# A change to a kernel

A Trainium2 kernel in Tile for eight cores. Each change is traced through the code before it is run; then its result is given, and at the end why.

## The inputs

From the reference program:

~~~python
kernel_name = 'mk_macaron_d1_jaxref_r8_aba1bb'
~~~

The reference program's inputs, by name, type and shape, before any split over the cores:

~~~text
L0_attn_x: bfloat16 [16, 256, 128]
L0_attn_w_q: bfloat16 [16, 128, 64]
L0_attn_w_k: bfloat16 [16, 128, 64]
L0_attn_w_v: bfloat16 [16, 128, 64]
L0_attn_w_o: bfloat16 [1024, 128]
L0_ffn_gate_weight: bfloat16 [8, 128]
L0_ffn_ln_gamma: bfloat16 [128]
L0_ffn_ln_beta: bfloat16 [128]
L0_ffn_wi: bfloat16 [8, 128, 512]
L0_ffn_wo: bfloat16 [8, 512, 128]
L0_ffn_conf_w1: bfloat16 [64, 128]
L0_ffn_conf_b1: bfloat16 [64]
L0_ffn_conf_w2: bfloat16 [1, 64]
L0_ffn_conf_b2: bfloat16 [1]
L0_ffn_comp_w: bfloat16 [1, 128]
L0_ffn_comp_b: bfloat16 [1]
~~~

## The kernel

This version passes the check below.

~~~python
import concourse.bass as bass
import concourse.tile as tile
from concourse import mybir
from concourse.masks import make_identity
F32 = mybir.dt.float32
BF = mybir.dt.bfloat16
F16 = mybir.dt.float16
ALU = mybir.AluOpType
ACTF = mybir.ActivationFunctionType
AX = mybir.AxisListType
EPS = 1e-5
NE = 8
CAP = 256
NSLOT = 1024
LIM = 128
RLO, RHI = 1e-30, 1e30
I32 = mybir.dt.int32
ALL = [list(range(8))]
def input_shard_spec():
    return {"L0_attn_x": (("core_a", "core_b", "hbm"), None, None)}
def kernel(tc, ins, outs):
    nc = tc.nc
    ins = {k: v[tuple(slice(None) for _ in v.shape)] for k, v in ins.items()}
    outs = [o[tuple(slice(None) for _ in o.shape)] for o in outs]
    V, S, T, G = nc.vector, nc.scalar, nc.tensor, nc.gpsimd
    with (
        tc.sbuf_pool(name="cst", bufs=1) as cst,
        tc.sbuf_pool(name="wk", bufs=1) as wk,
        tc.sbuf_pool(name="rot", bufs=2) as rot,
        tc.psum_pool(name="pa", bufs=2) as pa,
        tc.psum_pool(name="pb", bufs=4) as pb,
        tc.manual_schedule(engines={mybir.EngineType.PE, mybir.EngineType.Activation, mybir.EngineType.DVE}),
    ):
        def psA(dtype=F32, w=1024):
            return pa.tile([128, w], dtype, name="psA", tag="psA")
        def psB(dtype=F32, w=512):
            return pb.tile([128, w], dtype, name="psB", tag="psB")
        X = wk.tile([128, 4, 128], BF, name="X")
        gw = cst.tile([10, 128], BF, name="gw")
        nc.sync.dma_start(out=X[:].rearrange("p (b r) h -> p b r h", b=2),
                          in_=ins["L0_attn_x"].rearrange("b (p r) h -> p b r h", r=2))
        nc.scalar.dma_start(out=gw[0:8, :], in_=ins["L0_ffn_gate_weight"])
        nc.scalar.dma_start(out=gw[8:9, :], in_=ins["L0_ffn_ln_gamma"].rearrange("(o h) -> o h", o=1))
        nc.sync.dma_start(out=gw[9:10, :], in_=ins["L0_ffn_ln_beta"].rearrange("(o h) -> o h", o=1))
        WI = cst.tile([128, NE, 512], BF, name="WI")
        WO = cst.tile([128, NE, 4, 128], BF, name="WO")
        nc.sync.dma_start(out=WI[:], in_=ins["L0_ffn_wi"].rearrange("e h i -> h e i"))
        nc.sync.dma_start(out=WO[:], in_=ins["L0_ffn_wo"].rearrange("e (p c) h -> p e c h", c=4))
        WQ = cst.tile([128, 16, 64], BF, name="WQ")
        WK = cst.tile([128, 16, 64], BF, name="WK")
        WV = cst.tile([128, 16, 64], BF, name="WV")
        WP = cst.tile([128, 8, 128], BF, name="WP")
        nc.sync.dma_start(out=WQ[:], in_=ins["L0_attn_w_q"].rearrange("h d k -> d h k"))
        nc.sync.dma_start(out=WK[:], in_=ins["L0_attn_w_k"].rearrange("h d k -> d h k"))
        nc.sync.dma_start(out=WV[:], in_=ins["L0_attn_w_v"].rearrange("h d k -> d h k"))
        nc.sync.dma_start(out=WP[:], in_=ins["L0_attn_w_o"].rearrange("(c p) d -> p c d", p=128))
        WIv = WI[:].rearrange("h e (i c) -> h e i c", c=4)
        S.preload_act_table_set("natural_log_exp_and_others")
        ones = cst.tile([128, 512], BF, name="ones")
        V.memset(ones[:], 1.0)
        eps1 = cst.tile([128, 1], F32, name="eps1")
        V.memset(eps1[:], EPS)
        eps2 = cst.tile([128, 1], F32, name="eps2")
        V.memset(eps2[:], EPS * EPS)
        idb = cst.tile([128, 128], BF, name="idb")
        make_identity(nc, idb[:])
        tie = cst.tile([128, NE], F32, name="tie")
        G.iota(tie[:], pattern=[[1, NE]], base=0, channel_multiplier=0, allow_small_or_imprecise_dtypes=True)
        us = cst.tile([128, 128], BF, name="us")
        G.affine_select(out=us[:], in_=ones[:, 0:128], pattern=[[1, 128]], compare_op=ALU.is_gt, fill=0.0,
                        base=0, channel_multiplier=-1)
        ui = cst.tile([128, 128], BF, name="ui")
        G.affine_select(out=ui[:], in_=ones[:, 0:128], pattern=[[1, 128]], compare_op=ALU.is_ge, fill=0.0,
                        base=0, channel_multiplier=-1)
        class Moe:
            pass
        def warm(n, w=512):
            p = psB()
            for _ in range(n):
                T.matmul(p[:, 0:w], ones[:, 0:128], ones[:, 0:w], start=True, stop=True)
        def m_new(x, nm):
            M = Moe()
            M.x, M.nm = x, nm
            for f in ("st", "mv", "r", "nb", "xn", "xnT", "mx", "oh", "d", "rk", "slot", "base", "gk", "pl", "pr", "wt"):
                setattr(M, f, {})
            return M
        def tl(M, f, b, shape, dt=F32):
            if b in getattr(M, f):
                return getattr(M, f)[b]
            t = wk.tile(shape, dt, name=f"{M.nm}{f}{b}")
            getattr(M, f)[b] = t
            return t
        def m_stat(M, b, i):
            if i == 0:
                tl(M, "st", b, [128, 2, 6])
                tl(M, "mv", b, [128, 2, 2])
            V.bn_stats(out=M.st[b][:, i, :], in_=M.x[b][:, i, :])
            if i == 1:
                for k in range(2):
                    V.bn_aggr(out=M.mv[b][:, k, :], in_=M.st[b][:, k, :])
        def m_rs(M, b, two=True):
            w = 4 if two else 2
            a = wk.tile([128, w], F32, name=f"{M.nm}a{b}")
            if two:
                S.activation(a[:, 2:4], M.mv[b][:, :, 1], ACTF.Ln, scale=1.0 + EPS, bias=eps2[:])
            S.activation(a[:, 0:2], M.mv[b][:, :, 1], ACTF.Ln, bias=eps1[:])
            r = tl(M, "r", b, [128, w])
            S.activation(r[:], a[:], ACTF.Exp, scale=-0.5)
        def m_xn(M, b, engines):
            r, mv = M.r[b], M.mv[b]
            w = 2 if r.shape[1] == 4 else 0
            xn = tl(M, "xn", b, [128, 2, 128], BF)
            if "S" in engines:
                nb = tl(M, "nb", b, [128, 2])
                V.scalar_tensor_tensor(out=nb[:], in0=mv[:, :, 0], scalar=-1.0, in1=r[:, w:w + 2], op0=ALU.mult,
                                       op1=ALU.mult)
            for i in range(2):
                if engines[i] == "S":
                    S.activation(xn[:, i, :], M.x[b][:, i, :], ACTF.Identity, scale=r[:, w + i:w + i + 1],
                                 bias=nb[:, i:i + 1])
                else:
                    (V if engines[i] == "V" else G).tensor_scalar(
                        out=xn[:, i, :], in0=M.x[b][:, i, :], scalar1=mv[:, i, 0:1], scalar2=r[:, w + i:w + i + 1],
                        op0=ALU.subtract, op1=ALU.mult)
        def m_tr(M, b):
            pt = psB(BF, 1024)
            for i in range(2):
                T.transpose(pt[:, i * 128:(i + 1) * 128], M.xn[b][:, i, :], idb[:])
            xnT = tl(M, "xnT", b, [128, 256], BF)
            V.tensor_copy(xnT[:], pt[:, 0:256])
        def mm(o, l, rr, st=False, last=False):
            T.matmul(o, l, rr, start=st, stop=last, skip_group_check=True)
        def m_logit(M, b):
            pl = M.pl[b] = psB()
            for i, g in enumerate((bh, bl)):
                mm(pl[:, 0:16], ones[:, 0:128], g[:].rearrange("p j e -> p (j e)"), st=i == 0)
            for i in range(2):
                for g in (gh, gl):
                    mm(pl[:, 8 * i:8 * i + 8], M.xnT[b][:, i * 128:(i + 1) * 128], g[:], last=g is gl)
        def b8(t2):
            return t2.unsqueeze(2).to_broadcast([128, 2, 8])
        def be(t8):
            return t8.unsqueeze(1).to_broadcast([128, 2, 8])
        def m_top(M, b):
            L = M.pl[b][:, 0:16].rearrange("p (j e) -> p j e", j=2)
            mx = tl(M, "mx", b, [128, 2])
            V.tensor_reduce(out=mx[:], in_=L, axis=AX.X, op=ALU.max)
            oh = tl(M, "oh", b, [128, 2, 8], BF)
            V.tensor_tensor(out=oh[:], in0=L, in1=b8(mx[:]), op=ALU.is_ge)
            d = tl(M, "d", b, [128, 2, 8])
            V.tensor_tensor(out=d[:], in0=L, in1=b8(mx[:]), op=ALU.subtract)
        def m_rank(M, b):
            pr = M.pr[b] = psB()
            oh = M.oh[b]
            f = oh[:].rearrange("p j e -> p (j e)")
            mm(pr[:, 0:16], us[:], f, st=True)
            mm(pr[:, 0:8], us[:], oh[:, 1, :])
            mm(pr[:, 8:16], ui[:], oh[:, 0, :], last=b == 0)
            if b == 1:
                for q in range(2):
                    mm(pr[:, 0:16].rearrange("p (j e) -> p j e", j=2), ones[:, 0:128], be(M.oh[0][:, q, :]))
                for q in range(4):
                    mm(pr[:, 16:24], ones[:, 0:128], M.oh[q // 2][:, q % 2, :], last=q == 3)
        def m_slot(M, b):
            prv = M.pr[b][:, 0:16].rearrange("p (j e) -> p j e", j=2)
            ok = wk.tile([128, 2, 8], F32, name=f"{M.nm}ok{b}")
            V.scalar_tensor_tensor(out=ok[:], in0=prv, scalar=float(LIM), in1=M.oh[b][:], op0=ALU.is_lt, op1=ALU.mult)
            sl = wk.tile([128, 2, 8], F32, name=f"{M.nm}sl{b}")
            V.tensor_tensor(out=sl[:], in0=prv, in1=be(ebase[:]), op=ALU.add)
            V.tensor_tensor(out=sl[:], in0=sl[:], in1=ok[:], op=ALU.mult)
            slot = tl(M, "slot", b, [128, 2])
            V.tensor_reduce(out=slot[:], in_=sl[:], axis=AX.X, op=ALU.add)
            rk = tl(M, "rk", b, [128, 2, 8])
            V.tensor_copy(rk[:], prv)
        def m_base(M, b):
            hr = wk.tile([128, 2, 2], F32, name=f"{M.nm}hr{b}")
            G.tensor_scalar(out=hr[:, 0, :], in0=M.r[b][:, 0:2], scalar1=0.5, scalar2=1.0, op0=ALU.mult, op1=ALU.add)
            G.tensor_tensor(out=hr[:, 1, :], in0=M.mv[b][:, :, 0], in1=M.r[b][:, 0:2], op=ALU.mult)
            G.tensor_scalar(out=hr[:, 1, :], in0=hr[:, 1, :], scalar1=-0.5, scalar2=None, op0=ALU.mult)
            base = tl(M, "base", b, [128, 2, 128])
            for i in range(2):
                G.tensor_scalar(out=base[:, i, :], in0=M.x[b][:, i, :], scalar1=hr[:, 0, i:i + 1],
                                scalar2=hr[:, 1, i:i + 1], op0=ALU.mult, op1=ALU.add)
        def m_dsel(M, hf, j):
            V.tensor_scalar(out=M.D[:, hf, j, :], in0=iota[:, hf * 512:(hf + 1) * 512],
                            scalar1=M.slot[j // 2][:, j % 2:j % 2 + 1], scalar2=None, op0=ALU.is_equal)
        def second(M):
            r2 = wk.tile([128, 4, 8], F32, name="o_r2", tag="o_r2")
            for b in range(2):
                rb = r2[:, 2 * b:2 * b + 2, :]
                V.tensor_scalar(out=rb, in0=M.rk[b][:], scalar1=float(LIM - 1), scalar2=0.0, op0=ALU.subtract,
                                op1=ALU.max)
                V.tensor_tensor(out=rb, in0=rb, in1=M.oh[b][:], op=ALU.mult)
            with tc.For_i(0, NE, 1) as e:
                s2 = wk.tile([128, 4], F32, name="o_s2", tag="o_s2")
                V.tensor_copy(s2[:], r2[:, :, bass.ds(e, 1)].rearrange("p j o -> p (j o)"))
                D2 = wk.tile([128, 4, 128], BF, name="o_D2", tag="o_D2")
                p2 = psB()
                c2 = psB(BF, 1024)
                for j in range(4):
                    V.tensor_scalar(out=D2[:, j, :], in0=iota[:, 0:128], scalar1=s2[:, j:j + 1], scalar2=None,
                                    op0=ALU.is_equal)
                    T.matmul(p2[:, 0:128], M.xn[j // 2][:, j % 2, :], D2[:, j, :], start=j == 0, stop=j == 3)
                for j in range(4):
                    T.transpose(c2[:, j * 128:(j + 1) * 128], D2[:, j, :], idb[:])
                C2 = wk.tile([128, 512], BF, name="o_C2", tag="o_C2")
                V.tensor_copy(C2[:], c2[:, 0:512])
                X2 = wk.tile([128, 128], BF, name="o_X2", tag="o_X2")
                V.tensor_scalar(out=X2[:], in0=p2[:, 0:128], scalar1=gam, scalar2=bet, op0=ALU.mult, op1=ALU.add)
                wi2 = wk.tile([128, 512], BF, name="o_wi", tag="o_wi")
                V.tensor_copy(wi2[:], WI[:, bass.ds(e, 1), :].rearrange("h o i -> h (o i)"))
                wo2 = wk.tile([128, 4, 128], BF, name="o_wo", tag="o_wo")
                V.tensor_copy(wo2[:], WO[:, bass.ds(e, 1), :, :].rearrange("p o c h -> p (o c) h"))
                wi2v = wi2[:].rearrange("h (i c) -> h i c", c=4)
                h2 = psA()
                for c in range(4):
                    T.matmul(h2[:, c * 128:(c + 1) * 128], wi2v[:, :, c], X2[:], start=True, stop=True)
                H2 = wk.tile([128, 4, 128], BF, name="o_H2", tag="o_H2")
                S.activation(H2[:].rearrange("p c t -> p (c t)"), h2[:, 0:512], ACTF.Gelu)
                o2 = psB()
                for c in range(4):
                    T.matmul(o2[:, 0:128], H2[:, c, :], wo2[:, c, :], start=c == 0, stop=c == 3)
                e2 = wk.tile([128, 128], BF, name="o_e2", tag="o_e2")
                V.tensor_copy(e2[:], o2[:, 0:128])
                q2 = psA()
                for j in range(4):
                    T.matmul(q2[:, j * 128:(j + 1) * 128], C2[:, j * 128:(j + 1) * 128], e2[:], start=True, stop=True)
                for j in range(4):
                    V.scalar_tensor_tensor(out=M.base[j // 2][:, j % 2, :], in0=q2[:, j * 128:(j + 1) * 128],
                                           scalar=M.gk[j // 2][:, j % 2:j % 2 + 1], in1=M.base[j // 2][:, j % 2, :], op0=ALU.mult, op1=ALU.add)
        def m_alloc(M):
            M.D = wk.tile([128, 2, 4, 512], BF, name="D", tag="D")
            M.XT = wk.tile([128, NSLOT], BF, name="XT", tag="XT")
            M.C = wk.tile([128, NE, 512], BF, name="C", tag="C")
        def m_main(M, emit, done, pre=None, last=False):
            nm = M.nm
            D, XT, C = M.D, M.XT, M.C
            cnt = wk.tile([128, 8], F32, name=nm + "cnt")
            S.copy(cnt[:], M.pr[1][:, 16:24])
            every = wk.tile([128, 8, 8], F32, name=nm + "every")
            with tc.collective(replica_groups=ALL, shared_outs=[every[:]], sems=1) as cc:
                (rs,) = cc.sems
                cc.remote_dma_broadcast_einops(every[:], cnt[:], remote_sem=rs, repeat="R p e -> S p R e")
                cc.wait_inc(rs, 16, acquire=[every[:]])
            for b in range(2):
                S.activation(M.d[b][:], M.d[b][:], ACTF.Exp)
            S.preload_act_table(ACTF.Gelu)
            s16 = wk.tile([128, 4], F16, name=nm + "s16")
            for b in range(2):
                S.copy(s16[:, 2 * b:2 * b + 2], M.slot[b][:])
            pds = [psB(), psB()]
            def disp(hf, j):
                T.matmul(pds[hf][:], M.xn[j // 2][:, j % 2, :], D[:, hf, j, :], start=j == 0, stop=j == 3)
            phs, eos, pos = {}, {}, {}
            def ffn1(k):
                ph = phs[k] = psA()
                for a in range(2):
                    e = 2 * k + a
                    for c in range(4):
                        o = a * 512 + c * 128
                        T.matmul(ph[:, o:o + 128], WIv[:, e, :, c], XT[:, e * 128:(e + 1) * 128],
                                 start=True, stop=True)
            Hs = {}
            def gelu(k):
                H = Hs[k] = rot.tile([128, 2, 4, 128], BF, name="H")
                S.activation(H[:].rearrange("p a c t -> p (a c t)"), phs[k][:], ACTF.Gelu)
            def ffn2(k):
                po = pos[k] = psB()
                for a in range(2):
                    for c in range(4):
                        T.matmul(po[:, a * 128:(a + 1) * 128], Hs[k][:, a, c, :], WO[:, 2 * k + a, c, :],
                                 start=c == 0, stop=c == 3)
            def evac(k):
                eo = eos[k] = rot.tile([128, 256], BF, name="eo")
                V.tensor_copy(eo[:], pos[k][:, 0:256])
            def onehots(k):
                for e in (2 * k, 2 * k + 1):
                    V.tensor_scalar(out=C[:, e, :], in0=bc[:], scalar1=pidx[:, e:e + 1], scalar2=None, op0=ALU.is_equal)
            for j in range(4):
                if (0, j) not in done:
                    m_dsel(M, 0, j)
            for j in range(4):
                disp(0, j)
            S.activation(XT[:, 0:512], pds[0][:], ACTF.Identity, scale=gam, bias=bet)
            for j in range(4):
                if (1, j) not in done:
                    m_dsel(M, 1, j)
            for j in range(4):
                disp(1, j)
            V.tensor_scalar(out=XT[:, 512:1024], in0=pds[1][:], scalar1=gam, scalar2=bet, op0=ALU.mult, op1=ALU.add)
            pbc = psB(F16, 1024)
            for j in range(4):
                T.transpose(pbc[:, j * 128:(j + 1) * 128], s16[:, j:j + 1].to_broadcast([128, 128]), id16[:])
            bc = wk.tile([128, 512], F16, name=nm + "bc")
            V.tensor_copy(bc[:], pbc[:, 0:512])
            if pre:
                pre()
            ffn1(0)
            gelu(0)
            ffn1(1)
            gelu(1)
            onehots(0)
            m_base(M, 0)
            m_base(M, 1)
            ffn2(0)
            ffn1(2)
            gelu(2)
            evac(0)
            onehots(1)
            pc = psB()
            def comb(k):
                for a in range(2):
                    for j in range(4):
                        T.matmul(pc[:, j * 128:(j + 1) * 128], C[:, 2 * k + a, j * 128:(j + 1) * 128],
                                 eos[k][:, a * 128:(a + 1) * 128], start=(k == 0 and a == 0 and j == 0),
                                 stop=(k == 3 and a == 1), skip_group_check=True)
            ffn2(1)
            ffn1(3)
            gelu(3)
            comb(0)
            evac(1)
            onehots(2)
            sm = wk.tile([128, 4], F32, name=nm + "sm")
            off = wk.tile([128, 8], F32, name=nm + "off")
            em = wk.tile([128, 8, 8], F32, name=nm + "em")
            V.tensor_tensor(out=em[:], in0=every[:].rearrange("p r e -> p e r"),
                            in1=mask[:].unsqueeze(1).to_broadcast([128, 8, 8]), op=ALU.mult)
            for b in range(2):
                V.tensor_reduce(out=sm[:, 2 * b:2 * b + 2], in_=M.d[b][:], axis=AX.X, op=ALU.add)
            V.tensor_reduce(out=off[:], in_=em[:], axis=AX.X, op=ALU.add)
            wt = wk.tile([128, 4], F32, name=nm + "wt")
            V.reciprocal(wt[:], sm[:])
            ffn2(2)
            comb(1)
            evac(2)
            grs = {}
            for b in range(2):
                gr = grs[b] = wk.tile([128, 2, 8], F32, name=f"{nm}gr{b}")
                V.tensor_tensor(out=gr[:], in0=M.rk[b][:], in1=be(off[:]), op=ALU.add)
            cm = wk.tile([128, 1], F32, name=nm + "cm")
            V.tensor_reduce(out=cm[:], in_=cnt[:], axis=AX.X, op=ALU.max)
            for b in range(2):
                V.scalar_tensor_tensor(out=grs[b][:], in0=grs[b][:], scalar=float(CAP), in1=M.oh[b][:],
                                       op0=ALU.is_lt, op1=ALU.mult)
            onehots(3)
            for b in range(2):
                gk = tl(M, "gk", b, [128, 2])
                V.tensor_reduce(out=gk[:], in_=grs[b][:], axis=AX.X, op=ALU.add)
            flag = wk.tile([128, 1], I32, name=nm + "flag")
            V.tensor_scalar(out=flag[:], in0=cm[:], scalar1=float(LIM), scalar2=None, op0=ALU.is_gt)
            for b in range(2):
                V.scalar_tensor_tensor(out=M.gk[b][:], in0=M.gk[b][:], scalar=0.5, in1=wt[:, 2 * b:2 * b + 2],
                                       op0=ALU.mult, op1=ALU.mult)
            ffn2(3)
            comb(2)
            evac(3)
            comb(3)
            more = nc.values_load(flag[0:1, 0:1], min_val=0, max_val=1)
            with tc.If(more > 0):
                second(M)
            if not last:
                S.preload_act_table_set("natural_log_exp_and_others")
            for j in range(4):
                emit(j, pc[:, j * 128:(j + 1) * 128], M.gk[j // 2][:, j % 2:j % 2 + 1], M.base[j // 2][:, j % 2, :])
        M1 = m_new([X[:, 0:2, :], X[:, 2:4, :]], "m1")
        for j in range(4):
            m_stat(M1, j // 2, j % 2)
        pgw = psB(BF, 1024)
        T.transpose(pgw[:, 0:10], gw[:], idb[0:10, 0:10])
        gate10 = cst.tile([128, 10], F32, name="gate10")
        S.copy(gate10[:], pgw[:, 0:10])
        gate, gam, bet = gate10[:, 0:8], gate10[:, 8:9], gate10[:, 9:10]
        gg = cst.tile([128, 8], F32, name="gg")
        G.tensor_scalar(out=gg[:], in0=gate, scalar1=gam, scalar2=None, op0=ALU.mult)
        gh = cst.tile([128, 8], BF, name="gh")
        gl = cst.tile([128, 8], BF, name="gl")
        G.tensor_copy(gh[:], gg[:])
        G.tensor_tensor(out=gl[:], in0=gg[:], in1=gh[:], op=ALU.subtract)
        bg = cst.tile([128, 8], F32, name="bg")
        G.tensor_scalar(out=bg[:], in0=gate, scalar1=bet, scalar2=None, op0=ALU.mult)
        G.tensor_scalar(out=tie[:], in0=tie[:], scalar1=-(2.0 ** -24), scalar2=None, op0=ALU.mult)
        G.tensor_tensor(out=bg[:], in0=bg[:], in1=tie[:], op=ALU.add)
        bh = cst.tile([128, 2, 8], BF, name="bh")
        bl = cst.tile([128, 2, 8], BF, name="bl")
        bgb = bg[:].unsqueeze(1).to_broadcast([128, 2, 8])
        G.tensor_copy(bh[:], bgb)
        G.tensor_tensor(out=bl[:], in0=bgb, in1=bh[:], op=ALU.subtract)
        m_rs(M1, 0)
        m_rs(M1, 1)
        ebase = cst.tile([128, NE], F32, name="ebase")
        G.iota(ebase[:], pattern=[[128, NE]], base=1, channel_multiplier=0, allow_small_or_imprecise_dtypes=True)
        iota = cst.tile([128, NSLOT], F16, name="iota")
        G.iota(iota[:], pattern=[[1, NSLOT]], base=1, channel_multiplier=0, allow_small_or_imprecise_dtypes=True)
        id16 = cst.tile([128, 128], F16, name="id16")
        G.tensor_copy(id16[:], idb[:])
        pidx = cst.tile([128, NE], F32, name="pidx")
        G.iota(pidx[:], pattern=[[128, NE]], base=1, channel_multiplier=1, allow_small_or_imprecise_dtypes=True)
        mtab = cst.tile([128, 8, 8], F32, name="mtab")
        G.memset(mtab[:], 1.0)
        G.affine_select(out=mtab[:], in_=mtab[:], pattern=[[1, 8], [-1, 8]], compare_op=ALU.is_gt, fill=0.0,
                        base=0, channel_multiplier=0)
        vaug = wk.tile([128, 4, 16, 65], BF, name="vaug")
        G.memset(vaug[:, :, :, 64:65], 1.0)
        m_xn(M1, 0, "VS")
        m_xn(M1, 1, "VS")
        warm(6)
        m_tr(M1, 0)
        m_tr(M1, 1)
        warm(1)
        m_logit(M1, 0)
        m_logit(M1, 1)
        m_top(M1, 0)
        m_top(M1, 1)
        warm(1)
        m_rank(M1, 0)
        m_rank(M1, 1)
        warm(3)
        m_slot(M1, 0)
        m_slot(M1, 1)
        m_alloc(M1)
        pid = V.partition_id()
        mask = cst.tile([128, 8], F32, name="mask")
        x1 = [wk.tile([128, 2, 128], F32, name=f"x1{b}") for b in range(2)]
        A = m_new(x1, "at")
        def emit1(j, pcj, wkj, basej):
            b, i = divmod(j, 2)
            V.scalar_tensor_tensor(out=x1[b][:, i, :], in0=pcj, scalar=wkj, in1=basej, op0=ALU.mult, op1=ALU.add)
            m_stat(A, b, i)
            if i == 1:
                m_rs(A, b, two=False)
        m_main(M1, emit1, (), pre=lambda: V.tensor_copy(
            mask[:], mtab[:, bass.ds(pid, 1), :].rearrange("p a r -> p (a r)")))
        base2 = {}
        x2 = [wk.tile([128, 2, 128], F32, name=f"x2{b}") for b in range(2)]
        QK = wk.tile([128, 16, 512], BF, name="QK")
        wqf = WQ[:].rearrange("d h k -> d (h k)")
        wkf = WK[:].rearrange("d h k -> d (h k)")
        wvf = WV[:].rearrange("d h k -> d (h k)")
        def a_base(b):
            hr = wk.tile([128, 2, 2], F32, name=f"athr{b}")
            G.tensor_scalar(out=hr[:, 0, :], in0=A.r[b][:, 0:2], scalar1=1.0, scalar2=None, op0=ALU.add)
            G.tensor_tensor(out=hr[:, 1, :], in0=A.mv[b][:, :, 0], in1=A.r[b][:, 0:2], op=ALU.mult)
            G.tensor_scalar(out=hr[:, 1, :], in0=hr[:, 1, :], scalar1=-1.0, scalar2=None, op0=ALU.mult)
            bs = base2[b] = wk.tile([128, 2, 128], F32, name=f"base2{b}")
            for i in range(2):
                G.tensor_scalar(out=bs[:, i, :], in0=x1[b][:, i, :], scalar1=hr[:, 0, i:i + 1],
                                scalar2=hr[:, 1, i:i + 1], op0=ALU.mult, op1=ALU.add)
        def vproj(j, hf):
            p = psB()
            T.matmul(p[:], A.xnT[j // 2][:, (j % 2) * 128:(j % 2 + 1) * 128], wvf[:, hf * 512:(hf + 1) * 512],
                     start=True, stop=True)
            S.copy(vaug[:, j, hf * 8:(hf + 1) * 8, 0:64], p[:].rearrange("p (h k) -> p h k", h=8))
        def qkproj(u):
            b, hp = divmod(u, 8)
            p = psB()
            for i, w in enumerate((wqf, wkf)):
                T.matmul(p[:, i * 256:(i + 1) * 256], w[:, hp * 128:(hp + 1) * 128], A.xnT[b][:], start=True, stop=True)
            V.tensor_copy(QK[:, u, :], p[:])
        PTs, zns, zts, paccs = {}, {}, {}, {}
        rcs = wk.tile([128, 16, 4], F32, name="rcs")
        def score(u):
            ps = psA()
            for mi in range(2):
                for a in range(2):
                    T.matmul(ps[:, a * 512 + mi * 256:a * 512 + mi * 256 + 256],
                             QK[64 * a:64 * a + 64, u, 256 + mi * 128:256 + mi * 128 + 128],
                             QK[64 * a:64 * a + 64, u, 0:256], start=True, stop=True)
            PT = PTs[u] = rot.tile([128, 2, 2, 256], BF, name="PT", bufs=3)
            S.activation(PT[:].rearrange("p a m q -> p (a m q)"), ps[:], ACTF.Exp, scale=0.125)
        def pv(u):
            b, hp = divmod(u, 8)
            PT = PTs[u]
            pz = psB()
            for qt in range(2):
                for a in range(2):
                    o = (qt * 2 + a) * 65
                    for mi in range(2):
                        T.matmul(pz[:, o:o + 65], PT[:, a, mi, qt * 128:(qt + 1) * 128],
                                 vaug[:, 2 * b + mi, 2 * hp + a, :], start=mi == 0, stop=mi == 1)
            pzv = pz[:, 0:260].rearrange("p (g k) -> p g k", g=4)
            rc = rcs[:, u, :]
            V.reciprocal(rc, pzv[:, :, 64])
            if hp % 2 == 0:
                zns[u // 2] = rot.tile([128, 2, 256], BF, name="zn", bufs=3)
            V.tensor_tensor(out=zns[u // 2][:, :, (hp % 2) * 128:(hp % 2 + 1) * 128].rearrange(
                                "p q (a k) -> p q a k", a=2),
                            in0=pzv[:, :, 0:64].rearrange("p (q a) k -> p q a k", q=2),
                            in1=rc.rearrange("p (q a) -> p q a", q=2).unsqueeze(3).to_broadcast([128, 2, 2, 64]),
                            op=ALU.mult)
        def ztr(g):
            pzt = psB(BF, 1024)
            for qt in range(2):
                for c in range(2):
                    T.transpose(pzt[:, (qt * 2 + c) * 128:(qt * 2 + c + 1) * 128],
                                zns[g][:, qt, c * 128:(c + 1) * 128], idb[:])
            zT = zts[g] = rot.tile([128, 512], BF, name="zT", bufs=2)
            V.tensor_copy(zT[:], pzt[:, 0:512])
        def zproj(g):
            b, k = divmod(g, 4)
            if k == 0:
                paccs[b] = psB()
            po = paccs[b]
            for qt in range(2):
                for c in range(2):
                    mm(po[:, qt * 128:(qt + 1) * 128], zts[g][:, (qt * 2 + c) * 128:(qt * 2 + c + 1) * 128],
                       WP[:, 2 * k + c, :], st=k == 0 and c == 0 and qt == 0, last=k == 3 and c == 1)
        M3 = m_new(x2, "m3")
        def zout(b):
            for i in range(2):
                V.tensor_tensor(out=x2[b][:, i, :], in0=paccs[b][:, i * 128:(i + 1) * 128], in1=base2[b][:, i, :],
                                op=ALU.add)
        def attn_max():
            QKF = QK[:].rearrange("p u t -> p (u t)")
            VF = vaug[:].rearrange("p j h k -> p j (h k)")
            Z2 = wk.tile([128, 4, 1024], BF, name="g_Z")
            with tc.For_i(0, 8, 1) as hp:
                qk = wk.tile([128, 2, 512], BF, name="g_q", tag="g_q")
                vd = wk.tile([128, 4, 130], BF, name="g_v", tag="g_v")
                for b in range(2):
                    V.tensor_copy(qk[:, b, :], QKF[:, bass.ds(hp * 512 + b * 4096, 512)])
                V.tensor_copy(vd[:], VF[:, :, bass.ds(hp * 130, 130)])
                for b in range(2):
                    for a in range(2):
                        for qt in range(2):
                            p = slice(64 * a, 64 * a + 64)
                            ps = psB()
                            T.matmul(ps[:, 0:256], qk[p, b, qt * 128:qt * 128 + 128],
                                     qk[p, b, 256:512], start=True, stop=True)
                            nm = wk.tile([128, 1], F32, name="g_nm", tag="g_nm")
                            V.tensor_reduce(out=nm[:], in_=ps[:, 0:256], axis=AX.X, op=ALU.max)
                            V.tensor_scalar(out=nm[:], in0=nm[:], scalar1=-0.125, scalar2=None, op0=ALU.mult)
                            P = wk.tile([128, 256], BF, name="g_P", tag="g_P")
                            S.activation(P[:], ps[:, 0:256], ACTF.Exp, scale=0.125, bias=nm[:])
                            pt = psB(BF, 1024)
                            for mi in range(2):
                                T.transpose(pt[:, mi * 128:(mi + 1) * 128], P[:, mi * 128:(mi + 1) * 128], idb[:])
                            PT = wk.tile([128, 256], BF, name="g_PT", tag="g_PT")
                            V.tensor_copy(PT[:], pt[:, 0:256])
                            pz = psB()
                            for mi in range(2):
                                T.matmul(pz[:, 0:65], PT[:, mi * 128:(mi + 1) * 128],
                                         vd[:, 2 * b + mi, a * 65:a * 65 + 65],
                                         start=mi == 0, stop=mi == 1)
                            rc = wk.tile([128, 1], F32, name="g_rc", tag="g_rc")
                            V.reciprocal(rc[:], pz[:, 64:65])
                            V.tensor_scalar(out=Z2[:, 2 * b + qt, bass.ds(hp * 128 + a * 64, 64)],
                                            in0=pz[:, 0:64], scalar1=rc[:], scalar2=None, op0=ALU.mult)
            for j in range(4):
                zt = wk.tile([128, 1024], BF, name="g_zt", tag="g_zt")
                pt = psB(BF, 1024)
                for c in range(8):
                    T.transpose(pt[:, c * 128:(c + 1) * 128], Z2[:, j, c * 128:(c + 1) * 128], idb[:])
                V.tensor_copy(zt[:], pt[:])
                po = psB()
                for c in range(8):
                    T.matmul(po[:, 0:128], zt[:, c * 128:(c + 1) * 128], WP[:, c, :], start=c == 0, stop=c == 7)
                V.tensor_tensor(out=x2[j // 2][:, j % 2, :], in0=po[:, 0:128], in1=base2[j // 2][:, j % 2, :], op=ALU.add)
        m_xn(A, 0, "VS")
        warm(2)
        m_tr(A, 0)
        qkproj(0)
        qkproj(1)
        m_xn(A, 1, "GG")
        vproj(0, 0)
        score(0)
        vproj(1, 0)
        a_base(0)
        a_base(1)
        todo = {
            0: [lambda: vproj(0, 1)],
            1: [lambda: vproj(1, 1)],
            2: [lambda: m_tr(A, 1)],
            4: [lambda: vproj(2, 0)],
            5: [lambda: vproj(3, 0)],
            7: [lambda: vproj(2, 1)],
            8: [lambda: vproj(3, 1)],
            10: [lambda: zout(0), lambda: m_stat(M3, 0, 0), lambda: m_stat(M3, 0, 1)],
            11: [lambda: m_rs(M3, 0), lambda: m_xn(M3, 0, "GG"), lambda: m_base(M3, 0)],
            12: [lambda: m_tr(M3, 0)],
            13: [lambda: m_logit(M3, 0), lambda: m_top(M3, 0)],
            14: [lambda: m_rank(M3, 0), lambda: m_alloc(M3), lambda: m_slot(M3, 0)],
            15: [lambda: m_dsel(M3, 0, 0), lambda: m_dsel(M3, 0, 1)],
        }
        for u in range(16):
            if u + 1 < 16:
                score(u + 1)
            if u > 0:
                pv(u - 1)
            if u + 2 < 16:
                qkproj(u + 2)
            if u >= 3 and u % 2 == 1:
                ztr((u - 3) // 2)
            if u >= 4 and u % 2 == 0:
                zproj((u - 4) // 2)
            for f in todo.get(u, ()):
                f()
        pv(15)
        zproj(6)
        ztr(7)
        zproj(7)
        inr = wk.tile([128, 64], BF, name="inr")
        rcf = rcs[:].rearrange("p u g -> p (u g)")
        V.tensor_scalar(out=inr[:], in0=rcf, scalar1=RLO, scalar2=None, op0=ALU.is_ge)
        V.scalar_tensor_tensor(out=inr[:], in0=rcf, scalar=RHI, in1=inr[:], op0=ALU.is_le, op1=ALU.mult)
        pok = psB()
        T.matmul(pok[:, 0:64], ones[:, 0:128], inr[:], start=True, stop=True)
        lowest = wk.tile([128, 1], F32, name="lowest")
        V.tensor_reduce(out=lowest[:], in_=pok[:, 0:64], axis=AX.X, op=ALU.min)
        aflag = wk.tile([128, 1], I32, name="aflag")
        V.tensor_scalar(out=aflag[:], in0=lowest[:], scalar1=127.5, scalar2=None, op0=ALU.is_lt)
        zout(1)
        unsafe = nc.values_load(aflag[0:1, 0:1], min_val=0, max_val=1)
        again = [lambda: m_stat(M3, 0, 0), lambda: m_stat(M3, 0, 1), lambda: m_rs(M3, 0), lambda: m_xn(M3, 0, "GG"),
                 lambda: m_base(M3, 0), lambda: m_tr(M3, 0), lambda: m_logit(M3, 0), lambda: m_top(M3, 0),
                 lambda: m_rank(M3, 0), lambda: m_slot(M3, 0), lambda: m_dsel(M3, 0, 0), lambda: m_dsel(M3, 0, 1)]
        with tc.If(unsafe > 0):
            attn_max()
            for f in again:
                f()
        x3 = wk.tile([128, 4, 128], BF, name="x3")
        def emit3(j, pcj, wkj, basej):
            V.scalar_tensor_tensor(out=x3[:, j, :], in0=pcj, scalar=wkj, in1=basej, op0=ALU.mult, op1=ALU.add)
        m_stat(M3, 1, 0)
        m_stat(M3, 1, 1)
        m_rs(M3, 1)
        m_xn(M3, 1, "VS")
        warm(3)
        m_tr(M3, 1)
        warm(1)
        m_logit(M3, 1)
        m_top(M3, 1)
        warm(1)
        m_rank(M3, 1)
        warm(3)
        m_slot(M3, 1)
        m_main(M3, emit3, ((0, 0), (0, 1)), last=True)
        fin = wk.tile([128, 8, 512], BF, name="fin")
        with tc.collective(replica_groups=ALL, shared_outs=[fin[:]], sems=1) as cc:
            (rs,) = cc.sems
            cc.remote_dma_broadcast_einops(fin[:], x3[:].rearrange("p j h -> p (j h)"), remote_sem=rs,
                                           repeat="R p f -> S p R f")
            cc.wait_inc(rs, 16, acquire=[fin[:]])
        nc.sync.dma_start(out=outs[0].rearrange("(r b) (p a) h -> p r b (a h)", b=2, a=2),
                          in_=fin[:].rearrange("p r (b f) -> p r b f", b=2))
~~~

## The check

Each version is built for the chip and then run in the instruction-level simulator with its race detector on. The run must end, and the outputs must be finite and agree with the reference within bounds. A version can fail by a data race, a semaphore race, a deadlock, NaN or inf, wrong values, a read of memory that it has not written, or a refusal by the build. The simulator fills memory that was never written with NaN and refuses most reads of bytes that still belong to an earlier tile. Tile gives a tile its slot at its first write; tiles of one tag take their slots in the order in which the code first writes them, while other ready work may be reordered; a deadlock over slots is found when the kernel is built. The race detector takes semaphore waits and drains, with what follows from them, as order. Queue order serves between TensorE's matmuls and transposes, except in the row-tile case below; on another engine it does not order a compute instruction's write after an earlier compute instruction's read, whatever the distance. It also counts as data races, when nothing orders them, two engines on one PSUM bank and 32-partition quadrant, reads included; two matmuls from different row tiles of one tiling mode into one bank and quadrant; and two Pool instructions in which different Q7 cores both read or both write the same 16 partitions, the cores being counted from each operand's start partition. A wait on an engine's compute instruction covers its earlier compute instructions. Most reads of SBUF or PSUM bytes last written under another tensor's name are refused, padding included.

## Change 1, to the kernel above

~~~diff
--- before.py
+++ after.py
@@ -62,6 +62,7 @@
         V.memset(eps1[:], EPS)
         eps2 = cst.tile([128, 1], F32, name="eps2")
         V.memset(eps2[:], EPS * EPS)
+        pid = V.partition_id()
         idb = cst.tile([128, 128], BF, name="idb")
         make_identity(nc, idb[:])
         tie = cst.tile([128, NE], F32, name="tie")
@@ -287,7 +288,11 @@
                     m_dsel(M, 1, j)
             for j in range(4):
                 disp(1, j)
+            ffn1(0)
+            gelu(0)
             V.tensor_scalar(out=XT[:, 512:1024], in0=pds[1][:], scalar1=gam, scalar2=bet, op0=ALU.mult, op1=ALU.add)
+            ffn1(1)
+            gelu(1)
             pbc = psB(F16, 1024)
             for j in range(4):
                 T.transpose(pbc[:, j * 128:(j + 1) * 128], s16[:, j:j + 1].to_broadcast([128, 128]), id16[:])
@@ -295,64 +300,60 @@
             V.tensor_copy(bc[:], pbc[:, 0:512])
             if pre:
                 pre()
-            ffn1(0)
-            gelu(0)
-            ffn1(1)
-            gelu(1)
             onehots(0)
             m_base(M, 0)
             m_base(M, 1)
-            ffn2(0)
             ffn1(2)
             gelu(2)
+            ffn2(0)
             evac(0)
             onehots(1)
-            pc = psB()
+            pcs = [psB(), psB()]
             def comb(k):
-                for a in range(2):
-                    for j in range(4):
-                        T.matmul(pc[:, j * 128:(j + 1) * 128], C[:, 2 * k + a, j * 128:(j + 1) * 128],
-                                 eos[k][:, a * 128:(a + 1) * 128], start=(k == 0 and a == 0 and j == 0),
+                for j in range(4):
+                    for a in range(2):
+                        i = j % 2
+                        T.matmul(pcs[j // 2][:, i * 128:(i + 1) * 128], C[:, 2 * k + a, j * 128:(j + 1) * 128],
+                                 eos[k][:, a * 128:(a + 1) * 128], start=(k == 0 and a == 0 and i == 0),
                                  stop=(k == 3 and a == 1), skip_group_check=True)
-            ffn2(1)
-            ffn1(3)
-            gelu(3)
-            comb(0)
-            evac(1)
-            onehots(2)
             sm = wk.tile([128, 4], F32, name=nm + "sm")
             off = wk.tile([128, 8], F32, name=nm + "off")
             em = wk.tile([128, 8, 8], F32, name=nm + "em")
+            wt = wk.tile([128, 4], F32, name=nm + "wt")
+            cm = wk.tile([128, 1], F32, name=nm + "cm")
+            flag = wk.tile([128, 1], I32, name=nm + "flag")
+            grs = [wk.tile([128, 2, 8], F32, name=f"{nm}gr{b}") for b in range(2)]
+            for b in range(2):
+                V.tensor_reduce(out=sm[:, 2 * b:2 * b + 2], in_=M.d[b][:], axis=AX.X, op=ALU.add)
+            V.tensor_reduce(out=cm[:], in_=cnt[:], axis=AX.X, op=ALU.max)
+            ffn1(3)
+            gelu(3)
+            ffn2(1)
+            comb(0)
             V.tensor_tensor(out=em[:], in0=every[:].rearrange("p r e -> p e r"),
                             in1=mask[:].unsqueeze(1).to_broadcast([128, 8, 8]), op=ALU.mult)
-            for b in range(2):
-                V.tensor_reduce(out=sm[:, 2 * b:2 * b + 2], in_=M.d[b][:], axis=AX.X, op=ALU.add)
+            V.reciprocal(wt[:], sm[:])
+            evac(1)
             V.tensor_reduce(out=off[:], in_=em[:], axis=AX.X, op=ALU.add)
-            wt = wk.tile([128, 4], F32, name=nm + "wt")
-            V.reciprocal(wt[:], sm[:])
+            V.tensor_scalar(out=flag[:], in0=cm[:], scalar1=float(LIM), scalar2=None, op0=ALU.is_gt)
+            onehots(2)
+            for b in range(2):
+                V.tensor_tensor(out=grs[b][:], in0=M.rk[b][:], in1=be(off[:]), op=ALU.add)
+            onehots(3)
+            for b in range(2):
+                V.scalar_tensor_tensor(out=grs[b][:], in0=grs[b][:], scalar=float(CAP), in1=M.oh[b][:],
+                                       op0=ALU.is_lt, op1=ALU.mult)
             ffn2(2)
             comb(1)
             evac(2)
-            grs = {}
-            for b in range(2):
-                gr = grs[b] = wk.tile([128, 2, 8], F32, name=f"{nm}gr{b}")
-                V.tensor_tensor(out=gr[:], in0=M.rk[b][:], in1=be(off[:]), op=ALU.add)
-            cm = wk.tile([128, 1], F32, name=nm + "cm")
-            V.tensor_reduce(out=cm[:], in_=cnt[:], axis=AX.X, op=ALU.max)
-            for b in range(2):
-                V.scalar_tensor_tensor(out=grs[b][:], in0=grs[b][:], scalar=float(CAP), in1=M.oh[b][:],
-                                       op0=ALU.is_lt, op1=ALU.mult)
-            onehots(3)
             for b in range(2):
                 gk = tl(M, "gk", b, [128, 2])
                 V.tensor_reduce(out=gk[:], in_=grs[b][:], axis=AX.X, op=ALU.add)
-            flag = wk.tile([128, 1], I32, name=nm + "flag")
-            V.tensor_scalar(out=flag[:], in0=cm[:], scalar1=float(LIM), scalar2=None, op0=ALU.is_gt)
             for b in range(2):
                 V.scalar_tensor_tensor(out=M.gk[b][:], in0=M.gk[b][:], scalar=0.5, in1=wt[:, 2 * b:2 * b + 2],
                                        op0=ALU.mult, op1=ALU.mult)
+            comb(2)
             ffn2(3)
-            comb(2)
             evac(3)
             comb(3)
             more = nc.values_load(flag[0:1, 0:1], min_val=0, max_val=1)
@@ -360,8 +361,9 @@
                 second(M)
             if not last:
                 S.preload_act_table_set("natural_log_exp_and_others")
-            for j in range(4):
-                emit(j, pc[:, j * 128:(j + 1) * 128], M.gk[j // 2][:, j % 2:j % 2 + 1], M.base[j // 2][:, j % 2, :])
+            for b in range(2):
+                for i in range(2):
+                    emit(2 * b + i, pcs[b][:, i * 128:(i + 1) * 128], M.gk[b][:, i:i + 1], M.base[b][:, i, :])
         M1 = m_new([X[:, 0:2, :], X[:, 2:4, :]], "m1")
         for j in range(4):
             m_stat(M1, j // 2, j % 2)
@@ -418,16 +420,18 @@
         m_slot(M1, 0)
         m_slot(M1, 1)
         m_alloc(M1)
-        pid = V.partition_id()
         mask = cst.tile([128, 8], F32, name="mask")
         x1 = [wk.tile([128, 2, 128], F32, name=f"x1{b}") for b in range(2)]
         A = m_new(x1, "at")
         def emit1(j, pcj, wkj, basej):
             b, i = divmod(j, 2)
             V.scalar_tensor_tensor(out=x1[b][:, i, :], in0=pcj, scalar=wkj, in1=basej, op0=ALU.mult, op1=ALU.add)
-            m_stat(A, b, i)
             if i == 1:
+                m_stat(A, b, 0)
+                m_stat(A, b, 1)
                 m_rs(A, b, two=False)
+                if b == 0:
+                    m_xn(A, 0, "VS")
         m_main(M1, emit1, (), pre=lambda: V.tensor_copy(
             mask[:], mtab[:, bass.ds(pid, 1), :].rearrange("p a r -> p (a r)")))
         base2 = {}
@@ -467,7 +471,7 @@
                              QK[64 * a:64 * a + 64, u, 0:256], start=True, stop=True)
             PT = PTs[u] = rot.tile([128, 2, 2, 256], BF, name="PT", bufs=3)
             S.activation(PT[:].rearrange("p a m q -> p (a m q)"), ps[:], ACTF.Exp, scale=0.125)
-        def pv(u):
+        def pv(u, mid=None):
             b, hp = divmod(u, 8)
             PT = PTs[u]
             pz = psB()
@@ -480,6 +484,8 @@
             pzv = pz[:, 0:260].rearrange("p (g k) -> p g k", g=4)
             rc = rcs[:, u, :]
             V.reciprocal(rc, pzv[:, :, 64])
+            if mid:
+                mid()
             if hp % 2 == 0:
                 zns[u // 2] = rot.tile([128, 2, 256], BF, name="zn", bufs=3)
             V.tensor_tensor(out=zns[u // 2][:, :, (hp % 2) * 128:(hp % 2 + 1) * 128].rearrange(
@@ -555,21 +561,21 @@
                 for c in range(8):
                     T.matmul(po[:, 0:128], zt[:, c * 128:(c + 1) * 128], WP[:, c, :], start=c == 0, stop=c == 7)
                 V.tensor_tensor(out=x2[j // 2][:, j % 2, :], in0=po[:, 0:128], in1=base2[j // 2][:, j % 2, :], op=ALU.add)
-        m_xn(A, 0, "VS")
+        m_xn(A, 1, "GG")
         warm(2)
         m_tr(A, 0)
         qkproj(0)
         qkproj(1)
-        m_xn(A, 1, "GG")
         vproj(0, 0)
         score(0)
         vproj(1, 0)
+        qkproj(2)
         a_base(0)
         a_base(1)
         todo = {
             0: [lambda: vproj(0, 1)],
             1: [lambda: vproj(1, 1)],
-            2: [lambda: m_tr(A, 1)],
+            3: [lambda: m_tr(A, 1)],
             4: [lambda: vproj(2, 0)],
             5: [lambda: vproj(3, 0)],
             7: [lambda: vproj(2, 1)],
@@ -584,12 +590,11 @@
         for u in range(16):
             if u + 1 < 16:
                 score(u + 1)
+            if u + 3 < 16:
+                qkproj(u + 3)
+            zt = (lambda: ztr((u - 3) // 2)) if u >= 3 and u % 2 == 1 else None
             if u > 0:
-                pv(u - 1)
-            if u + 2 < 16:
-                qkproj(u + 2)
-            if u >= 3 and u % 2 == 1:
-                ztr((u - 3) // 2)
+                pv(u - 1, zt)
             if u >= 4 and u % 2 == 0:
                 zproj((u - 4) // 2)
             for f in todo.get(u, ()):
~~~

### Trace

1. Hunks in order.
 - `pid = V.partition_id()` moves up beside the constants.
 - `ffn1(0)`, `gelu(0)`, `ffn1(1)`, `gelu(1)` move up around the DVE write of `XT[:, 512:1024]` (tags psA, H).
 - `ffn1(2)`/`gelu(2)` go ahead of `ffn2(0)`, and `ffn1(3)`/`gelu(3)` ahead of `ffn2(1)` (H, bufs=2).
 - `pc` becomes `pcs`, two psB tiles; `comb` takes j outside a.
 - `sm`, `cm`, `em`, `wt`, `off`, `flag`, `grs` and `onehots` are reordered on DVE; `comb(2)` precedes `ffn2(3)`.
 - The emit loop indexes `pcs[b]`; `emit1` postpones its statistics and calls `m_xn(A, 0, "VS")`.
 - `pv` gains `mid`, which runs `ztr` between its reciprocal and its multiply.
 - `m_xn(A, 1, "GG")` moves up, `qkproj` runs one step earlier, and `m_tr(A, 1)` moves from step 2 to step 3.

2. `pid`: its only use is `mtab[:, bass.ds(pid, 1), :]` in `pre`, on the same engine V and after the new definition. `mtab` and `mask` are still made before `m_main` runs. This closes.

3. Does the early `ffn1` read unwritten `XT`? `ffn1(0)` takes e=0,1, columns 0:256; `ffn1(1)` takes e=2,3, columns 256:512. Both lie in `XT[:, 0:512]`, written from `pds[0]` by the Identity activation above. `ffn1(2)` and `ffn1(3)` read 512:1024, and the DVE write stands before both. Tile tracks these reads after writes. Each psA tile is 4 KiB, two banks; `ph0` and `ph1` fill the two slots, `ph2` waits on `gelu(0)` and `ph3` on `gelu(1)`, both earlier on ACT. This closes.

4. Can the H rotation deadlock? H has two slots. `gelu(2)` is the first write of H2 and needs H0 released; H0's last reader is `ffn2(0)`, now later in the code. The queues are ACT: gelu(0), gelu(1), gelu(2), gelu(3); PE: ffn1(0), ffn1(1), the pbc transposes, ffn1(2), ffn2(0), ffn1(3), ffn2(1). `gelu(2)` waits for `ffn2(0)`, and `ffn2(0)` needs only H0 from `gelu(0)`, WO and a psB slot. The psB slots ahead of it are freed by the XT writes and the `bc` copy, none of which sits behind `gelu(2)`. `ffn1(3)` needs `gelu(1)`. `gelu(3)` waits for `ffn2(1)`, which needs `gelu(1)`. No edge goes back from `ffn2(0)` to `gelu(2)`, so ACT stalls briefly while PE proceeds. A slot taken at first write, with the other engine free to run on, gives no cycle.

5. psB, four slots. First writes after `pbc` run pos0, pos1, pcs0, pcs1, pos2, pos3. At `comb(0)`: pos1 and the two `pcs`, three live. `ffn2(2)` adds pos2, four at most, while `evac(1)` frees pos1. `evac(1)` stands on DVE behind `em` and the reciprocal; `em` needs `every`, whose broadcast reads `cnt` alone, copied by ACT at the start of `m_main`. No core waits here for another core's FFN of the same `m_main`. `ffn2(3)` writes pos3 after `comb(2)`, which needs `evac(2)`, so pos2 is free as well.

6. Does `second` still fit with two `pcs` tiles held? p2 and c2 take the other two slots. `o2` comes after `C2` and `X2`, the DVE reads that free c2 and p2; the `h2` matmuls depend on `X2`, which stands behind `C2` on DVE. Pos3 is freed by `evac(3)` before the If. The peak is four, exactly the pool.

7. `eo` has two slots. `evac(2)` reuses that of eo0, read by `comb(0)` earlier on PE; `evac(3)` reuses eo1's, read by `comb(1)`. `comb(2)` needs `evac(2)` and `onehots(2)`, both ahead of it with no dependence on it. This closes.

8. Accumulation bits in `comb`. For k=0: j=0, a=0 starts pcs0 and clears its bank; j=0, a=1 adds onto 0:128; j=1, a=0 without start writes 128:256, where the bits are clear, and overwrites; a=1 adds. j=2 starts pcs1, and j=3 follows as j=1 did. The Trainium skill's page on PSUM says that a matmul with `first_mm` clears the whole 2 KiB bank's bits, and that without it a clear bit means overwrite. No second start falls in either bank: k=1..3 give `start=False`. The sums hold.

9. DVE reordering. `sm` reads `M.d`, exponentiated before the Gelu preload; `cm` reads `cnt`; `flag` reads `cm` after that reduce. `off` reads `em`, `grs` reads `off`, `gk` reads `grs`, and the 0.5 scale reads `wt` after the reciprocal. `mask` is written by `pre` before `em`. `values_load(flag...)` and `second` come after the last `gk` write. Every read has an earlier writer under its own name.

10. Emit. Calls j=0..3 map to `pcs[0][:, 0:128]`, `pcs[0][:, 128:256]`, then `pcs[1]`; `comb` used `j // 2` and `j % 2` alike. In `emit1` at i=1 both halves of `x1[b]` are written before `m_stat(A, b, 0)`, which creates `st` and `mv`, and `m_stat(A, b, 1)` aggregates. `m_rs` with `two=False` gives width 2, so `m_xn` uses w=0; `nb` precedes the ACT call.

11. Attention indices. `score(u+1)` reads QK[u+1]. Before the loop, qkproj 0, 1 and 2 exist; at u=0 `score(1)` is served, at u=7 `score(8)` has qkproj(8) from u=5, and the last, qkproj(15), falls at u=12. qkproj(8) needs `A.xnT[1]`: `m_tr(A, 1)` at the end of u=3 precedes u=5, and `vproj(2, 0)` at u=4 follows as well. `A.xn[1]` is written by Pool before the loop, from `x1[1]`, `mv` and `r`, which `emit1` has finished.

12. `ztr` inside `pv`. At u=3, pv(2) calls `ztr(0)`; `zns[0]` was filled by pv(0) and pv(1) at u=1 and 2. At u=15 `ztr(6)` reads pv(12) and pv(13), finished at u=14. The lambda is called in its own iteration, so `u` is right. The psB tiles live there are pz, pzt and `paccs[b]`; earlier `p` tiles are freed by prior DVE or ACT copies, so three of four. DVE runs reciprocal, zT copy, multiply; the zT copy needs only PE transposes of finished `zns`. zT bufs=2: `ztr(2)` at u=7 reuses the slot of zT0, read by `zproj(0)` at u=4. No cycle.

13. Bank sharing: each psB tile is its own bank, and DVE reads of pz beside transposes into pzt use different banks. `score` still gives its two row tiles separate banks (`a * 512` fp32). Pool instructions start at partition 0, so each core keeps its own 16 partitions.

14. No fault was met. The riskiest new access is H2's write in `gelu(2)` ahead of H0's last reader; it closes because `ffn2(0)` needs only `gelu(0)` and sits on another queue. The full psB pool in `second` is next, and it fits. The forecast is a pass.

Verdict before the run: it passes the check (chance of passing: 82 in 100).

### Result

The version deadlocked.

~~~text
concourse.bass_interp.DeadlockException: Deadlock detected!
Tile psB_547 (needed by I-526, BassTileConditionalBlock from kernel.py::360) is waiting for a slot of tag 'psB' (without tag= or offset=, a tile's tag is its name) of pool 'pb' (bufs=4); only 2 of that tag's slots are held (by psB_405, psB_406), but this control-flow block can't start until as many are free as its body uses.
If the tiles on a line above must be live at the same time, raise bufs= for their tag or give some of them another tag.
Core 0, ins I-592, InstLoadActFuncSet from kernel.py::363 deadlocked waiting for instruction I-526, BassTileConditionalBlock from kernel.py::360 to start in instruction I-592
Core 0, ins I-593, InstTensorScalarPtr from kernel.py::428 deadlocked waiting for instruction I-588, InstTensorScalarPtr from kernel.py::230 to complete in instruction I-593
Core 0, ins I-593, InstTensorScalarPtr from kernel.py::428 deadlocked waiting for instruction I-526, BassTileConditionalBlock from kernel.py::360 to start in instruction I-593
Core 0, ins I-594, InstTensorScalarPtr from kernel.py::428 deadlocked waiting for instruction I-589, InstTensorScalarPtr from kernel.py::230 to complete in instruction I-594
Core 0, ins I-594, InstTensorScalarPtr from kernel.py::428 deadlocked waiting for instruction I-593, InstTensorScalarPtr from kernel.py::428 to start in instruction I-594
Core 0, ins I-597, InstBNStats from kernel.py::98 deadlocked waiting for instruction I-593, InstTensorScalarPtr from kernel.py::428 to complete in instruction I-597
Core 0, ins I-597, InstBNStats from kernel.py::98 deadlocked waiting for instruction I-594, InstTensorScalarPtr from kernel.py::428 to start in instruction I-597
Core 0, ins I-598, InstBNStats from kernel.py::98 deadlocked waiting for instruction I-597, InstBNStats from kernel.py::98 to start in instruction I-598
Core 0, ins I-599, InstBNStatsAggregate from kernels/tile_
~~~

## Trying a fix

The message says that the conditional block at line 360 waits for psB slots while only psB_405 and psB_406 are held. This control-flow block starts only when as many psB slots are free as its body uses. Those two tiles are likely `pcs`, held until `emit`. In `second`, `p2`, `c2` and `o2` take psB: three slots, while 4 - 2 = 2 are free. The one `pc` left three. Step 6 lets `o2` reuse a slot inside the block, but the slots are counted before entry. The line `pcs = [psB(), psB()]` set it off. I-592, I-593 and the following waits only stand behind the block; the last line is cut. A repair can lower the body's use to two and keep both `pcs`. `q2` uses only columns 0:512 of its psA tile, so its second bank can hold `o2`'s sums. `attn_max` starts with no `pcs` held.

~~~diff
--- before.py
+++ after.py
@@ -219,10 +219,9 @@
                 H2 = wk.tile([128, 4, 128], BF, name="o_H2", tag="o_H2")
                 S.activation(H2[:].rearrange("p c t -> p (c t)"), h2[:, 0:512], ACTF.Gelu)
-                o2 = psB()
+                q2 = psA()
                 for c in range(4):
-                    T.matmul(o2[:, 0:128], H2[:, c, :], wo2[:, c, :], start=c == 0, stop=c == 3)
+                    T.matmul(q2[:, 512:640], H2[:, c, :], wo2[:, c, :], start=c == 0, stop=c == 3)
                 e2 = wk.tile([128, 128], BF, name="o_e2", tag="o_e2")
-                V.tensor_copy(e2[:], o2[:, 0:128])
-                q2 = psA()
+                V.tensor_copy(e2[:], q2[:, 512:640])
                 for j in range(4):
                     T.matmul(q2[:, j * 128:(j + 1) * 128], C2[:, j * 128:(j + 1) * 128], e2[:], start=True, stop=True)
~~~

The body now uses two psB tiles, `p2` and `c2`, beside the two `pcs`: four of four. It still uses two psA tiles, `h2` and `q2`, and `gelu(3)` frees the last outer one. The sums for `e2` lie in the second bank of `q2`; the four later matmuls start in the first, after `e2` is read, so no bank is shared. The remaining risk is a fault in the attention reordering that the build had not reached. Chance of passing: 87 in 100.

The patched version passed the check.

The pass confirms that the block can start with both `pcs` held. It does not show that the flag sent any core into `second`, so the values from `q2[:, 512:640]` may be untested, and the patched version was not run on a chip. The patch cures the fault for the check. It keeps every part of the change; `q2` now takes its psA slot before the `e2` copy. The code shows no other place to mend.

## Why change 1 failed

The deciding rule comes from the message: the block "can't start until as many are free as its body uses". Slots that the body would free on its way do not count towards its start. Before the change a single `pc` lay across the block, and the body's three tiles took the other slots of `bufs=4`, so the sum was exactly met.

On a chip. The build stops while the instructions are being ordered, so no program exists and nothing reaches a chip.

The trace in hindsight. Step 6 went wrong, at the right place. It asked whether `second` fits beside the two `pcs` tiles, then gave "The peak is four, exactly the pool". That took the hand-out of slots tile by tile inside the conditional block to be enough, though the slots are also counted before entry.

The passing kernel could not settle which count holds: one `pc` plus three is four by the block's count, step 6's way of counting gives no more, and four slots suffice for either. The printed lines gave the numbers: three `psB()` calls in `second`, two in `pcs`, four in `bufs=4`, and the emit loop reading `pcs[b]` after the block.

Step 14 repeats the false fit ("and it fits") and ranks the H rotation as the riskiest access; the message names nothing there. The message does not touch step 12's count of psB tiles live at `ztr`, and the patched version keeps those lines and passes.

To carry over. When a change makes more tiles of a tag live across a `tc.If` or another control-flow block, add the tiles held over the block that its body does not use to the slots its body uses, and compare the sum with `bufs`. Here each of the body's three tiles counted as a slot, finished with or not. A body that makes more tiles than `bufs`, such as that of `attn_max`, can still start when no tile of the tag is held over it.
